# A change to a kernel

A Trainium2 kernel in raw Bass. Each change is traced through the code before it is run; then its result is given, and at the end why.

## The inputs

From the reference program:

~~~python
kernel_name = 'mk_sandwich_d1_jaxref_r4_2120cc'
_drawn_inputs = setup_inputs
def setup_inputs(seed: int=0):
    np.random.seed(seed)
    _w = jnp.asarray
    def _L0_attn_setup():
        import jax, jax.numpy as jnp
        import numpy as np
        DIM = 512
        HIDDEN = 1024
        BATCH = 4
        SEQ = 512
        key = jax.random.key(seed)
        ks = jax.random.split(key, 4)
        scale_in = 1.0 / np.sqrt(DIM)
        scale_out = 1.0 / np.sqrt(HIDDEN)
        return {'x': jax.random.normal(ks[0], (BATCH, SEQ, DIM), dtype=jnp.float32), 'W_in': jax.random.normal(ks[1], (HIDDEN, DIM), dtype=jnp.float32) * scale_in, 'b_in': jnp.zeros((HIDDEN,), dtype=jnp.float32), 'W_out': jax.random.normal(ks[2], (DIM, HIDDEN), dtype=jnp.float32) * scale_out, 'b_out': jnp.zeros((DIM,), dtype=jnp.float32), 'gamma': jnp.ones((HIDDEN,), dtype=jnp.float32), 'beta': jnp.zeros((HIDDEN,), dtype=jnp.float32)}
    _L0_attn_in = _L0_attn_setup()
    def _L0_ffn_setup():
        import jax, jax.numpy as jnp
        import numpy as np
        B, S, H, I = (1, 64, 512, 1536)
        def _quantized_matmul(x, w, scale):
            wq = w.astype(jnp.float8_e4m3fn).astype(x.dtype)
            y = jnp.einsum('bsi,io->bso', x, wq)
            return y * scale
        key = jax.random.key(seed)
        ks = jax.random.split(key, 7)
        return {'x': jax.random.normal(ks[0], (B, S, H), dtype=jnp.float32), 'gate_w': jax.random.normal(ks[1], (H, I), dtype=jnp.float32) * 0.02, 'up_w': jax.random.normal(ks[2], (H, I), dtype=jnp.float32) * 0.02, 'down_w': jax.random.normal(ks[3], (I, H), dtype=jnp.float32) * 0.02, 'gate_scale': jax.random.uniform(ks[4], (I,), dtype=jnp.float32, minval=0.5, maxval=1.5), 'up_scale': jax.random.uniform(ks[5], (I,), dtype=jnp.float32, minval=0.5, maxval=1.5), 'down_scale': jax.random.uniform(ks[6], (H,), dtype=jnp.float32, minval=0.5, maxval=1.5)}
    _L0_ffn_in = _L0_ffn_setup()
    _d = {'L0_attn_x': _L0_attn_in['x'], 'L0_attn_W_in': _L0_attn_in['W_in'], 'L0_attn_b_in': _L0_attn_in['b_in'], 'L0_attn_W_out': _L0_attn_in['W_out'], 'L0_attn_b_out': _L0_attn_in['b_out'], 'L0_attn_gamma': _L0_attn_in['gamma'], 'L0_attn_beta': _L0_attn_in['beta'], 'L0_ffn_gate_w': _L0_ffn_in['gate_w'], 'L0_ffn_up_w': _L0_ffn_in['up_w'], 'L0_ffn_down_w': _L0_ffn_in['down_w'], 'L0_ffn_gate_scale': _L0_ffn_in['gate_scale'], 'L0_ffn_up_scale': _L0_ffn_in['up_scale'], 'L0_ffn_down_scale': _L0_ffn_in['down_scale']}
    _x0 = _d['L0_attn_x']
    _d['L0_attn_x'] = jax.random.normal(jax.random.fold_in(jax.random.key(seed), 1), (2, 1024, 512), dtype=_x0.dtype)
    del _x0
    return _d
def setup_inputs(seed=0):
    import zlib
    import numpy as np
    out = dict(_drawn_inputs(seed))
    spreads = {'L0_attn_b_in': (0.0, 0.1),
     'L0_attn_b_out': (0.0, 0.1),
     'L0_attn_gamma': (1.0, 0.2),
     'L0_attn_beta': (0.0, 0.1)}
    factors = {}
    for name, (base, spread) in spreads.items():
        noise = np.random.default_rng([zlib.crc32(name.encode()), seed]).standard_normal(out[name].shape)
        drawn = base * np.exp(spread * noise) if base else spread * noise
        out[name] = jnp.asarray(drawn.astype(out[name].dtype))
    for name, factor in factors.items():
        out[name] = (out[name] * factor).astype(out[name].dtype)
    return out
~~~

## The kernel

This version passes the check below. Parts that the changes do not touch are left out, as marked.

~~~python
from contextlib import ExitStack
from dataclasses import dataclass, field
import concourse.bass as bass
from concourse import mybir
P = 128
F32 = mybir.dt.float32
F32R = mybir.dt.float32r
I32 = mybir.dt.int32
ALU = mybir.AluOpType
ACT = mybir.ActivationFunctionType
AX_X = mybir.AxisListType.X
LN_EPS = 1e-5
# ... lines 13 to 41 left out
class Timetable:
    def __init__(self, last_step):
        self.jobs = {}
        self.last_step = last_step
        self.tensor_before = None
    def add(self, engine, name, steps, after, rank, two_ports=False, no_ports=False):
        self.jobs[name] = Job(engine, steps, list(after), rank, two_ports, no_ports)
    def tensor(self, name, steps, after, rank=0.0):
        after = list(after)
        if self.tensor_before is not None:
            after.append((self.tensor_before, 0.0))
        self.tensor_before = name
        self.add("tensor", name, steps, after, rank)
    def lay(self):
        open_jobs = {e: [] for e in ENGINE_FREE}
        for name, job in self.jobs.items():
# ... lines 58 to 66 left out
        free = dict(ENGINE_FREE)
        shared_until, pool_until = -60.0, -60.0
        tick = -600
        while len(begin) < len(self.jobs) or running:
# ... lines 71 to 79 left out
            for engine, names in open_jobs.items():
# ... lines 81 to 96 left out
                if engine == "gpsimd" and job.steps > 1 and not job.no_ports and any(
                        self.jobs[v].two_ports and self.jobs[v].ready <= now and self.jobs[v].rank < job.rank
                        for v in open_jobs["vector"]):
# ... lines 100 to 106 stand in the diff
                if engine == "vector" and job.two_ports:
# ... lines 108 to 111 left out
U_STEPS, Y_STEPS, TRANSPOSE_STEPS, GATE_UP_STEPS, DOWN_STEPS, FIRST_U_STEPS, ROUND_STEPS = 7.0, 14.0, 1.0, 3.9, 1.9, 7.4, 2.8
ROOT_STEPS, NORM_STEPS, RESIDUAL_STEPS, LOW_STEPS = 1.7, 2.8, 2.8, 1.6
SIDE_STEPS = 0.95
BEHIND_TENSOR, BEHIND_SIDE, BEHIND_POOL = 1.0, 0.3, 0.5
ISSUE_STEPS, LOAD_STEPS, LOAD_LANDS = 1.0, 1.5, 7.0
# ... lines 117 to 138 stand in the diff
    TH = T // batch
    def side(engine, name, after, rank, steps=SIDE_STEPS, two_ports=False):
        t.add(engine, name, steps, after, rank, two_ports)
    def rank(n, k):
        return 100.0 * n + k
    def pair(*name):
        return [(*name, h) for h in range(2)]
    def norm_x(n, after, k):
        for b in range(batch):
            for h in range(2):
                side("vector", ("x_half", n, b, h), after, k)
            side("vector", ("x_whole", n, b), [(v, 0.0) for v in pair("x_half", n, b)], k)
# ... lines 151 to 170 stand in the diff
        side("vector", ("y_whole", n, b), [(v, 0.0) for v in pair("y_half", n, b)], k)
        side("gpsimd", ("y_root", n, b), [(("y_whole", n, b), 0.2)], k, ROOT_STEPS)
# ... lines 173 to 179 stand in the diff
                side("vector", ("residual", n, b, h), [(("y_norm", n, b, h), 0.2)], k, two_ports=True)
# ... lines 181 to 187 left out
    def transpose_x1(n, b, after, k):
        t.tensor(("t2", n, b), TRANSPOSE_STEPS, [(v, 0.2) for v in pair("r_norm", n, b)] + after, k)
        for h in range(2):
# ... lines 191 to 209 stand in the diff
        if n < LAST:
            side("gpsimd", ("z_norm", n, b), [(("z_root", n, b), 0.0)], k, NORM_STEPS)
            done = [("z_norm", n, b)]
        else:
            for h in range(2):
                side("vector", ("z_norm", n, b, h), [(("z_root", n, b), BEHIND_POOL)], k, two_ports=True)
            done = pair("z_norm", n, b)
        if n < LAST or b < batch - 1:
            side("gpsimd", ("z_add", n, b), [(v, 0.2) for v in done], k, RESIDUAL_STEPS)
        else:
            for h in range(2):
                side("vector", ("z_add", n, b, h), [(v, 0.2) for v in done], k)
    def load(name, after, parts=1):
        t.add("sync", name, ISSUE_STEPS * parts, after, 0.0)
# ... lines 224 to 235 stand in the diff
    def weights():
        before = {}
        def behind(strand, name):
            after = [(before[strand], 0.0)] if strand in before else []
            before[strand] = name
            return after
        for i in range(NP):
# ... lines 243 to 250 left out
            if by_transfer(i):
# ... lines 252 to 257 left out
                t.add("gpsimd", ("settle", i), SETTLE_ISSUE_STEPS,
# ... lines 259 to 264 stand in the diff
                j = bank_before(i)
# ... lines 266 to 271 left out
            for h in range(2):
                side("vector", ("peak", i, h), done(i) + behind("peak", ("peak", i, h)) + [(peaks_from, 0.0)], PEAK_RANK + 0.01 * i)
# ... lines 274 to 279 stand in the diff
    for j in range(KH):
# ... lines 281 to 284 left out
        for jj in range(4):
            side("scalar", ("first_u_copy", q, jj), [(("first_u", q), BEHIND_TENSOR)], 0)
    norm_x(1, x_landed[1], -2)
    for b in range(batch):
# ... lines 289 to 295 stand in the diff
        x_landed[n] = load(("x_load", n), [(("t1", n - 1, b), X_BEHIND if n < 4 else 0.3) for b in range(batch)], parts=batch)
        norm_x(n, x_landed[n], rank(n - 1, 10) if n > 2 else X2)
# ... lines 298 to 358 stand in the diff
        down(LAST, i, rank(NB, 9))
# ... lines 360 to 366 left out
def recurrent_sandwich_kernel(nc, x, w_in_t, w_out_t, b_in, beta, gamma, b_out, gate_w, up_w, down_w,
                              gate_scale, up_scale, down_scale, identity, out):
    batch, seq, dim = x.shape
    hidden = w_in_t.shape[1]
    inner = gate_w.shape[1]
    KD = dim // P
    KH = hidden // P
    KI = inner // P
    T = 128
    NB = seq // T
    LAST = NB - 1
    CH = KH * batch
    RING = 2 * T
    TOK = batch * T
    HALF = dim // 2
    TH = T // batch
    QUADS = KH // 4
    MS = KH // 2
# ... lines 385 to 387 left out
    with ExitStack() as ctx:
        def sb(name, shape, dt=F32):
            return ctx.enter_context(nc.sbuf_tensor(name, shape, dt))
        def ps(name, shape):
            return ctx.enter_context(nc.psum_tensor(name, shape, F32))
        def sem(name):
            return ctx.enter_context(nc.semaphore(name))
        w_in_sb = sb("w_in_sb", [P, KD, hidden])
# ... lines 396 to 402 left out
        cols = sb("cols", [P, 3, KH])
# ... lines 404 to 408 left out
        pieces = []
# ... lines 410 to 417 left out
        NP = len(pieces)
# ... lines 419 to 421 left out
        x_norm_t = sb("x_norm_t", [P, KD, TOK])
        pairs = sb("pairs", [P, RING, CH, 2])
        pairs_by_batch = pairs[:, :, :, :].rearrange("p s (b j) k -> p s b j k", b=batch)
        x_res = [sb(f"x_res{i}", [P, batch, dim]) for i in range(2)]
        y = sb("y", [P, batch, dim])
# ... lines 427 to 433 stand in the diff
        fused_lo = sb("fused_lo", [P, NF, TOK], F32R)
        z = sb("z", [P, batch, dim])
        OWN = 3
        raw_own = sb("raw_own", [P, OWN, dim])
        raw = [raw_own[:, r, :] for r in range(OWN)] + [z[:, b, :] for b in range(batch)] + [
            x_res[1][:, b, :] for b in range(batch)] + [x1_norm[:, b, :] for b in range(batch)]
        EARLY_RAW, LATE_RAW, EARLY = len(raw), len(raw) - 2 * batch, GATE_UP_PIECES
        raw_of = [i % EARLY_RAW if i < EARLY else (i - EARLY) % LATE_RAW for i in range(NP)]
        raw_use = [raw_of[:i].count(raw_of[i]) for i in range(NP)]
        def raw_before(i):
            return max((j for j in range(i) if raw_of[j] == raw_of[i]), default=None)
        NR = 4
        rounders_own = sb("rounders", [P, NR, dim], F32R)
        rounders = [rounders_own[:, r, :] for r in range(NR)] + [
            x1_lo[:, b * KD // 2:(b + 1) * KD // 2, :].rearrange("p k t -> p (k t)") for b in range(batch)]
        rounder_of = [i % len(rounders) if i < EARLY else (i - EARLY) % NR for i in range(NP)]
# ... lines 450 to 455 left out
        norms = sb("norms", [P, 10, batch])
# ... lines 457 to 470 stand in the diff
            return max((j for j in bank_of if j < i and bank_of[j] == bank_of[i]), default=None)
# ... lines 472 to 474 left out
        s_w_in_in = [sem(f"s_w_in_in{m}") for m in range(MS)]
        s_w_out_in = sem("s_w_out_in")
        s_ident_in = sem("s_ident_in")
        s_raw_in = [sem(f"s_raw_in{r}") for r in range(EARLY_RAW)]
# ... lines 479 to 483 left out
        s_cleared = sem("s_cleared")
        s_bias = sem("s_bias")
# ... lines 486 to 488 left out
        s_peak = sem("s_peak")
# ... lines 490 to 495 stand in the diff
        s_blank = sem("s_blank")
# ... lines 497 to 504 left out
        s_x_norm_t = sem("s_x_norm_t")
# ... lines 506 to 513 stand in the diff
        s_x1 = sem("s_x1")
# ... lines 515 to 520 left out
        s_fused = sem("s_fused")
# ... lines 522 to 541 left out
        def z_normed(tile):
# ... lines 543 to 562 stand in the diff
            return max(i for i in range(EARLY) if raw_of[i] == r)
        def last_in_rounder(r):
            return max(i for i in range(NP) if rounder_of[i] == r)
        def last_rounded_in(bank):
            return tensor_pieces(max(i for i in bank_of if bank_of[i] == bank) + 1)
        at = timetable(NB, T, batch, KH, KI, NP, raw_before, bank_before, rounder_before, PEAKS_FROM)
# ... lines 569 to 577 left out
        def _(eng):
# ... lines 579 to 603 left out
            def load_late():
# ... lines 605 to 609 left out
                for j in range(KH):
# ... lines 611 to 617 stand in the diff
                if n >= 2:
                    eng.wait_ge(s_out_ready, batch * (n - 1))
                for b in range(batch):
                    eng.dma_start(x_res[n % 2][b:P:batch, :, :], x_blocks[n][b]).then_inc(s_x_res_in, 16)
# ... lines 622 to 640 left out
        def _(eng):
# ... lines 642 to 647 left out
            def transpose_x():
                for n in range(NB):
# ... lines 650 to 661 stand in the diff
                            ins = eng.transpose(bank[:, k * P:(k + 1) * P], x_in[:, b, k * P:(k + 1) * P],
                                                ident[:, :])
                        ins.then_inc(s_t1, 1)
            def project_first_u():
                for m in range(MS):
                    yield HEAD + FIRST["first_u"][m]
                    if m == 0:
                        eng.wait_ge(s_x_norm_t, 1)
# ... lines 670 to 677 left out
                for quad in range(QUADS):
# ... lines 679 to 681 left out
                    eng.wait_ge(s_first_u, quad + 1)
# ... lines 683 to 688 left out
                    ins.then_inc(s_u_psum, 1)
            def project_u():
# ... lines 691 to 712 stand in the diff
                for n in range(NB):
                    for b in range(batch):
                        for part in range(4):
                            yield at["y", n, b, part]
# ... lines 717 to 725 stand in the diff
                                    eng.wait_ge(s_x1_lo, batch * (LAST - 1) + b + 1)
                            for j in range(2 * part, 2 * part + 2):
                                ins = eng.matmul(wide[b][:, :],
# ... lines 729 to 731 left out
                        ins.then_inc(s_y_psum, 1)
            def transpose_x1():
                for n in range(NB):
                    for b in range(batch):
                        yield at["t2", n, b]
# ... lines 737 to 743 stand in the diff
                            eng.wait_ge(s_y_copied, 2 * (tile + 1))
                        for k in range(KD):
                            ins = eng.transpose(x1_bank(n, b)[:, k * P:(k + 1) * P], x1_norm[:, b, k * P:(k + 1) * P],
                                                ident[:, :])
                        ins.then_inc(s_t2, 1)
            def gate_up_products():
                for p in range(NB):
                    for i in range(KI):
# ... lines 752 to 754 left out
                            eng.wait_ge(s_x1_lo, batch * (p + 1))
# ... lines 756 to 767 stand in the diff
                                    ins = eng.matmul(gate_up[g][:, v, :], w_q[:, k, i * P:(i + 1) * P],
                                                     part[:, k, :], start=(k == 0 and part is x1_hi),
                                                     stop=(k == KD - 1 and part is x1_lo))
                        ins.then_inc(s_gate_up, 1)
            def down_products():
                for p in range(NB):
                    for i in range(KI):
# ... lines 775 to 781 left out
                        for b in range(batch):
# ... lines 783 to 791 left out
                            if i == KI - 1:
                                ins.then_inc(s_z_psum, 1)
                        if i < KI - 1:
                            ins.then_inc(s_down, 1)
            def round_weights():
                for i in bank_of:
# ... lines 798 to 800 left out
                        eng.wait_ge(s_signed_ident, 2)
# ... lines 802 to 809 stand in the diff
                               ).then_inc(s_rounded, 1)
# ... lines 811 to 813 left out
        def _(eng):
            def clear():
# ... lines 816 to 844 stand in the diff
            def whole_stats(w, tile):
# ... lines 846 to 1030 left out
        def _(eng):
            def warm_up():
# ... lines 1033 to 1035 left out
                eng.wait_ge(s_bias, 1)
# ... lines 1037 to 1041 left out
            def copy_x():
                for n in range(NB):
# ... lines 1044 to 1054 stand in the diff
                        ins.then_inc(s_x_norm_t, 1)
            def copy_first_u():
                parts = [(0, m, wide[m], 2) for m in range(MS)] + [(1, quad, wide[quad], 4) for quad in range(QUADS)]
                for part, (g, m, bank, columns) in enumerate(parts):
                    for jj in range(columns):
                        yield HEAD + FIRST["first_u_copy"][m] + jj if g == 0 else at["first_u_copy", m, jj]
                        j = columns * m + jj
                        if jj == 0:
                            eng.wait_ge(s_u_psum, part + 1)
# ... lines 1064 to 1067 left out
                                ACT.Identity, bias=u_bias[:, j:j + 1])
                    ins.then_inc(s_first_u, 1)
# ... lines 1070 to 1088 stand in the diff
                for t in range(NB * T):
# ... lines 1090 to 1097 stand in the diff
                        for h in range(2):
# ... lines 1099 to 1149 left out
        def _(eng):
            def prepare():
                yield HEAD
                eng.memset(minus_half[:, :], -0.5).then_inc(s_minus_half, 1)
                eng.wait_ge(s_minus_half, 1)
# ... lines 1155 to 1192 left out
            def low_parts():
                for p in range(NB):
                    for i in range(KI):
                        yield at["low", p, i]
                        f = i % NF
                        eng.wait_ge(s_fused_hi, KI * p + i + 1)
                        eng.tensor_tensor(fused_lo[:, f, :], fused[:, f, :],
                                          fused_hi[:, f, :].bitcast(F32), ALU.subtract).then_inc(s_fused_lo, 1)
            def add_constants():
                for i in range(NP):
                    if not by_transfer(i):
                        continue
                    yield at["add", i]
                    eng.wait_ge(s_raw_in[raw_of[i]], 16 * (raw_use[i] + 1))
                    eng.wait_ge(s_constant, i + 1)
                    eng.dma_start(raw[raw_of[i]], rounders[rounder_of[i]].bitcast(F32),
                                  accum_op=ALU.add).then_inc(s_summed[raw_of[i]], 16)
            def settle_weights():
                for i in range(NP):
                    if not by_transfer(i):
                        continue
                    yield at["settle", i]
# ... lines 1215 to 1221 stand in the diff
            weave(*strands)
# ... lines 1223 to 1255 left out
~~~

## The check

Each version is built for the chip and then run in the instruction-level simulator with its race detector on. The run must end, and the outputs must be finite and agree with the reference within bounds. A version can fail by a data race, a semaphore race, a deadlock, NaN or inf, wrong values, a read of memory that it has not written, or a refusal by the build. The simulator fills memory that was never written with NaN and refuses most reads of bytes that still belong to an earlier tile.

## Change 1, to the kernel above

~~~diff
--- before.py
+++ after.py
@@ -100,7 +100,10 @@
                     continue
                 names.remove(name)
                 begin[name] = now
-                free[engine] = now + job.steps
+                steps = job.steps
+                if engine not in ("vector", "scalar") and 0 <= now < self.last_step:
+                    steps *= PACE
+                free[engine] = now + steps
                 running.append((free[engine], name))
                 if engine == "gpsimd" and not job.no_ports:
                     pool_until = free[engine]
@@ -117,22 +120,39 @@
 ADD_ISSUE_STEPS, SETTLE_ISSUE_STEPS, SUM_STEPS, SUM_LANDS = 2.2, 1.9, 3.0, 6.0
 ENGINE_FREE = {"tensor": -4.0, "vector": -18.0, "scalar": -1.5, "gpsimd": -20.0, "sync": -24.0, "dma": -9.5}
 LAG = 3
+NG, NF = 2, 3
+PACE = 1.05
 DOWN_RANK, NEGATE_RANK, ISSUE_RANK, PEAK_RANK, FIRST_X1_RANK = 20.0, 0.0, -2.0, 150.0, -4.0
-Y_AT_CHUNK = (3, 10)
-LATE_Y_AT_CHUNK = {0: (4, 12), 1: (4, 11), 5: (2, 8), 6: (3, 11)}
+FIRST_Y_AT_CHUNK = 4
+BETWEEN = {
+    1: {1: "y023", 8: "y1", 10: "x0 x1", 12: "u0", 14: "u1", 15: "u2 t0 u3 t1 Y001"},
+    2: {1: "y023", 7: "y1", 9: "x0 x1", 10: "u0", 12: "u1", 14: "u2", 15: "u3 t0 t1 Y0"},
+    3: {5: "y1", 7: "x0 x1", 8: "u0", 9: "u1", 11: "u2", 14: "u3", 15: "Y001 t0 t1 Y023"},
+    4: {3: "y101", 4: "y123", 6: "x0 x1", 7: "u0", 8: "u1", 9: "u2", 10: "u3", 14: "Y001", 15: "Y023 t0 t1 Y1"},
+    5: {12: "t0", 13: "t1", 14: "Y001", 15: "Y023"},
+    6: {4: "y1", 12: "t0 t1"},
+}
 GATE_UP_PIECES = 24
 TENSOR_FIRST = 16
 X2 = -1.2
 X_BEHIND = 8.0
-PEAKS_FROM = 60.0
+PEAKS_FROM = 120.0
 WARM_PRODUCTS = 4
+POOL_PIECES = (5, 7, 11, 15, 19, 23, 25, 27)
+ADD_STEPS, LIFT_RANK = 2.7, 0.0
 W_OUT_FROM, W_OUT_EVERY = 8.0, 6.0
 def by_transfer(i):
     return i >= 28 or i in (9, 13, 17, 21)
+def by_pool(i):
+    return i in POOL_PIECES
+def pool_pieces(i):
+    return sum(by_pool(k) for k in range(i))
+def by_tensor(i):
+    return not by_transfer(i) and not by_pool(i)
 def transfer_pieces(i):
     return sum(by_transfer(k) for k in range(i))
 def tensor_pieces(i):
-    return i - transfer_pieces(i)
+    return sum(by_tensor(k) for k in range(i))
 def timetable(NB, T, batch, KH, KI, NP, raw_before, bank_before, rounder_before, peaks_from):
     t = Timetable(NB * T)
     LAST = NB - 1
@@ -151,20 +171,27 @@
             side("gpsimd", ("x_root", n, b), [(("x_whole", n, b), 0.2)], k, ROOT_STEPS)
             side("gpsimd", ("x_norm", n, b), [(("x_root", n, b), 0.0)], k, NORM_STEPS)
     def transpose_x(n, b, k):
-        t.tensor(("t1", n, b), TRANSPOSE_STEPS, [(("x_norm", n, b), 0.2)], k)
+        after = [(v, 0.2) for v in pair("y_copy", n - 2, b)] if n >= 4 else []
+        if n == 3:
+            after = [(("fuse", 0, KI - NG + b), 0.2)]
+        t.tensor(("t1", n, b), TRANSPOSE_STEPS, [(("x_norm", n, b), 0.2)] + after, k)
         for h in range(2):
             side("scalar", ("t1_copy", n, b, h), [(("t1", n, b), 0.5)], k)
     def project_u(n, m, k):
-            after = [((*("t1_copy", n, b), h), 0.2) for b in range(batch) for h in range(2)]
+            g = m // 2
+            after = [(v, 0.2) for v in pair("t1_copy", n, g)]
             if m >= 2:
                 after += [(("u_copy", n, m - 2, q), 0.2) for q in range(4)]
             t.tensor(("u", n, m), U_STEPS, after, k)
+            free = [((n - 2) * T + TH * (g + 1), 1.0)] if n > 1 else []
             for q in range(4):
-                side("scalar", ("u_copy", n, m, q), [(("u", n, m), BEHIND_TENSOR)], k)
-    def project_y(n, b, k):
-        for part in range(4):
+                side("scalar", ("u_copy", n, m, q), [(("u", n, m), BEHIND_TENSOR)] + free, k)
+    def project_y(n, b, k, parts=range(4)):
+        for part in parts:
             t.tensor(("y", n, b, part), Y_STEPS / 4,
                      [(T * n + TH * (b + 1), 0.5)] + (w_out_landed + rows_landed if (n, b) == (0, 0) else []), k)
+        if 3 not in parts:
+            return
         for h in range(2):
             side("vector", ("y_copy", n, b, h), [(("y", n, b, 3), BEHIND_TENSOR)], k)
             side("vector", ("y_half", n, b, h), [(("y_copy", n, b, h), 0.0)], k)
@@ -173,7 +200,8 @@
         for h in range(2):
             side("vector", ("y_norm", n, b, h), [(("y_root", n, b), BEHIND_POOL)], k, two_ports=True)
         if n < LAST or b < batch - 1:
-            side("gpsimd", ("residual", n, b), [(v, 0.2) for v in pair("y_norm", n, b)], k, RESIDUAL_STEPS)
+            side("gpsimd", ("residual", n, b),
+                 [(v, 0.2) for v in pair("y_norm", n, b)] + [(("landed", "x_res", n), LOAD_LANDS)], k, RESIDUAL_STEPS)
             summed = [("residual", n, b)] * 2
         else:
             for h in range(2):
@@ -191,19 +219,19 @@
             side("scalar", ("x1_high", n, b, h), [(("t2", n, b), 0.5)], k)
             side("vector", ("x1_low", n, b, h), [(("t2", n, b), 0.5)] + [(v, 0.4) for v in pair("x1_high", n, b)], k)
     def gate_up(p, i, after, k):
-        if KI * p + i >= 3:
-            after = after + [(("fuse", *divmod(KI * p + i - 3, KI)), 0.1)]
+        if KI * p + i >= NG:
+            after = after + [(("fuse", *divmod(KI * p + i - NG, KI)), 0.1)]
         t.tensor(("gate_up", p, i), GATE_UP_STEPS, after, k)
         side("scalar", ("gate", p, i), [(("gate_up", p, i), BEHIND_TENSOR)], k)
         side("vector", ("fuse", p, i), [(("gate", p, i), BEHIND_SIDE)], k)
-        before = [(("down", *divmod(KI * p + i - 3, KI)), 0.1)] if KI * p + i >= 3 else []
+        before = [(("down", *divmod(KI * p + i - NF, KI)), 0.1)] if KI * p + i >= NF else []
         side("scalar", ("high", p, i), [(("fuse", p, i), BEHIND_SIDE)] + before, k)
         side("gpsimd", ("low", p, i), [(("high", p, i), 0.1)], k, LOW_STEPS)
     def down(p, i, k, after=()):
         t.tensor(("down", p, i), DOWN_STEPS, [(("low", p, i), 0.1), *after], k)
-    def norm_z(n, b, after, k):
+    def norm_z(n, b, after, k, k_copy=None):
         for h in range(2):
-            side("vector", ("z_copy", n, b, h), [(after, BEHIND_TENSOR)], k)
+            side("vector", ("z_copy", n, b, h), [(after, BEHIND_TENSOR)], k if k_copy is None else k_copy)
             side("vector", ("z_half", n, b, h), [(("z_copy", n, b, h), 0.0)], k)
         side("vector", ("z_whole", n, b), [(v, 0.0) for v in pair("z_half", n, b)], k)
         side("gpsimd", ("z_root", n, b), [(("z_whole", n, b), 0.2)], k, ROOT_STEPS)
@@ -224,12 +252,18 @@
         t.add("dma", ("landed", *name), LOAD_STEPS * parts, [(name, 0.0)], 0.0)
         return [(("landed", *name), LOAD_LANDS)]
     def done(i):
+        if by_pool(i):
+            return [(("drop", i), 0.3)]
         return [(("settled", i), SUM_LANDS)] if by_transfer(i) else [(v, 0.2) for v in pair("take", i)]
     def read(i):
+        if by_pool(i):
+            return [(("drop", i), 0.3)]
         return [(("settled", i), SUM_LANDS)] if by_transfer(i) else [(("round", i), 0.3)]
     def unrounded(i):
         if by_transfer(i):
             return [(("summed", i), SUM_LANDS)] + [(v, 0.2) for v in pair("negate", i)]
+        if by_pool(i):
+            return [(("drop", i), 0.3)]
         return [(("round", i), 0.3)]
     def converted(pieces):
         return [v for i in pieces for v in done(i)]
@@ -259,6 +293,10 @@
                       [(("summed", i), SUM_LANDS)] + [(v, 0.2) for v in pair("negate", i)]
                       + behind("settle", ("settle", i)), ISSUE_RANK, no_ports=True)
                 t.add("dma", ("settled", i), SUM_STEPS, [(("settle", i), 0.0)], 0.0)
+            elif by_pool(i):
+                side("gpsimd", ("lift", i), [(("constant", i), 0.3)] + behind("lift", ("drop", i)), LIFT_RANK + 0.01 * i,
+                     ADD_STEPS)
+                side("gpsimd", ("drop", i), [(("lift", i), 0.1)], LIFT_RANK + 0.01 * i, ADD_STEPS)
             else:
                 k = -1 + 0.01 * i if i < TENSOR_FIRST else 98 + 0.01 * i
                 after = [(("constant", i), 0.2)] + behind("round", ("round", i))
@@ -274,6 +312,8 @@
         for step in range(4):
             after = [(v, 0.0) for v in pair("peak", NP - 1)] if step == 0 else [(("guard", step - 1), 0.0)]
             side("vector", ("guard", step), after + (done(NP - 1) if step == 3 else []), PEAK_RANK)
+    for n in range(2):
+        load(("x_res", n), [(T * n + 40.0, 0.0)], parts=batch)
     x_landed = {1: load(("x_load", 1), [(-18.0, 0.0)], parts=batch)}
     rows_landed = load(("rows",), [(2.0, 0.0)], parts=3)
     w_out_landed = []
@@ -289,7 +329,7 @@
         transpose_x(1, b, -1.5)
     for m in range(2):
         project_u(1, m, 3)
-    project_y(0, 0, 60)
+    project_y(0, 0, -4.5)
     for m in range(2, KH // 2):
         project_u(1, m, 3)
     def next_x(n):
@@ -298,61 +338,83 @@
     next_x(2)
     for b in range(batch):
         transpose_x(2, b, rank(1, 0))
+    project_u(2, 0, 3.5)
+    project_u(2, 1, 3.5)
     project_y(0, 1, -5)
-    project_u(2, 0, rank(1, 4))
-    project_u(2, 1, rank(1, 4))
     def split_next(p, tiles):
         for b in tiles:
             if p == 0:
-                scaled = [(("take", i, h), 0.1) for i in range(NP) if not by_transfer(i) for h in range(2)]
+                scaled = [(("take", i, h), 0.1) for i in range(NP) if by_tensor(i) for h in range(2)]
             elif p < LAST - 1:
                 scaled = [((*("z_copy", p - 1, b), h), 0.1) for h in range(2)]
             else:
                 scaled = [(("y_copy", p, b, h), 0.1) for h in range(2)]
-            transpose_x1(p, b, scaled, rank(p + 1, 5) if p > 0 else FIRST_X1_RANK)
+            transpose_x1(p, b, scaled, rank(p, 6) if p > 1 else rank(p + 1, 5) if p > 0 else FIRST_X1_RANK)
+    def lay_first(p, n):
+        for m in range(2, KH // 2):
+            split_next(0, [m - 2])
+            project_u(n, m, rank(n - 1, 4))
+        next_x(n + 1)
+        low = [(v, 0.2) for b in range(batch) for v in pair("x1_low", p, b)]
+        for i in range(KI):
+            after = list(low) if i == 0 else []
+            if i % 4 == 0:
+                after += converted(range(2 * i, 2 * i + 8))
+            if i == 2:
+                after += converted(i for i in range(NP) if by_tensor(i))
+            if i == FIRST_Y_AT_CHUNK:
+                project_y(p + 1, 0, rank(n - 1, 6))
+            gate_up(p, i, after, rank(n - 1, 7) + 0.1 * i)
+            if i >= LAG:
+                down(p, i - LAG, rank(n - 1, 7) + 0.1 * i, after=converted([GATE_UP_PIECES + i - LAG]))
+        project_y(p + 1, 1, rank(n - 1, 6))
+        for i in range(KI - LAG, KI):
+            if i == KI - LAG:
+                for b in range(batch):
+                    transpose_x(3, b, rank(n, 0))
+            if i == KI - 1:
+                project_u(3, 0, rank(n, 4))
+            down(p, i, rank(n - 1, 9), after=converted([GATE_UP_PIECES + i]))
+        project_u(3, 1, rank(n, 4))
+        split_next(1, [0])
+        project_u(3, 2, rank(n, 4))
+        split_next(1, [1])
+        project_u(3, 3, rank(n, 4))
+        project_y(2, 0, rank(n, 6), [0, 1])
+    def lay_between(p, item):
+        kind, number = item[0], int(item[1])
+        parts = [int(c) for c in item[2:]] or range(4)
+        if kind == "y":
+            project_y(p + 1, number, rank(p + 1, 8), parts)
+        elif kind == "Y":
+            project_y(p + 2, number, rank(p + 2, 6), parts)
+        elif kind == "x":
+            transpose_x(p + 3, number, rank(p + 1, 0))
+        elif kind == "u":
+            project_u(p + 3, number, rank(p + 1, 4))
+        elif kind == "t":
+            split_next(p + 1, [number])
+    lay_first(0, 2)
     for p in range(LAST):
         n = p + 2
+        if p > 0:
+            if n + 1 <= LAST:
+                next_x(n + 1)
+            for i in range(KI + LAG + 1):
+                for item in BETWEEN[p].get(i, "").split():
+                    lay_between(p, item)
+                if i < KI:
+                    low = [(v, 0.2) for b in range(batch) for v in pair("x1_low", p, b)] if i == 0 else []
+                    gate_up(p, i, low, rank(n - 1, 4.5) + 0.01 * i)
+                if LAG <= i < KI + LAG:
+                    down(p, i - LAG, rank(n - 1, 7 if i < KI else 9) + 0.1 * i)
+        for b in range(batch):
+            norm_z(p, b, ("down", p, KI - 1), rank(n - 1, 20) if p > 0 else rank(n, 30), rank(n - 1, 5) if p > 0 else None)
         if n <= LAST:
-            for m in range(2 if p == 0 else 1, KH // 2):
-                if m == 2:
-                    split_next(p, range(batch) if p > 0 else [0])
-                if m == 3 and p == 0:
-                    split_next(p, [1])
-                project_u(n, m, rank(n - 1, 4))
-        if n + 1 <= LAST:
-            next_x(n + 1)
-        low = [((*("x1_low", p, b), h), 0.2) for b in range(batch) for h in range(2)]
-        for i in range(KI):
-            after = list(low) if i == 0 else []
-            if p == 0 and i % 4 == 0:
-                after += converted(range(2 * i, 2 * i + 8))
-            if p == 0 and i == 2:
-                after += converted(i for i in range(NP) if not by_transfer(i))
-            for b in range(batch):
-                if i == LATE_Y_AT_CHUNK.get(p, Y_AT_CHUNK)[b]:
-                    project_y(p + 1, b, rank(n - 1, 6))
-            gate_up(p, i, after, rank(n - 1, 7) + 0.1 * i)
-            if i >= LAG:
-                down(p, i - LAG, rank(n - 1, 7) + 0.1 * i, after=converted([GATE_UP_PIECES + i - LAG]) if p == 0 else ())
-        for i in range(KI - LAG, KI):
-            if i == KI - LAG and KI == LATE_Y_AT_CHUNK.get(p, Y_AT_CHUNK)[1]:
-                project_y(p + 1, 1, rank(n - 1, 6))
-            if n + 1 <= LAST and i == KI - LAG:
-                for b in range(batch):
-                    transpose_x(n + 1, b, rank(n, 0))
-            if n + 1 <= LAST and i == KI - 1:
-                project_u(n + 1, 0, rank(n, 4))
-            if p == LAST - 2 and i == KI - 1:
-                split_next(p + 1, range(batch))
-            if p == LAST - 1 and i == KI - LAG + 1:
-                split_next(LAST, [0])
-            down(p, i, rank(n - 1, 9), after=converted([GATE_UP_PIECES + i]) if p == 0 else ())
-        for b in range(batch):
-            norm_z(p, b, ("down", p, KI - 1), rank(n, 30))
-    split_next(LAST, [batch - 1])
+            load(("x_res", n), [(("z_add", p, b), 0.2) for b in range(batch)], parts=batch)
     for i in range(KI):
         low = [((*("x1_low", LAST, b), h), 0.2) for b in range(batch) for h in range(2)] if i == 0 else []
-        gate_up(LAST, i, low, rank(NB, 7) + 0.1 * i)
+        gate_up(LAST, i, low, rank(LAST, 4.5) + 0.01 * i)
         if i >= LAG:
             down(LAST, i - LAG, rank(NB, 7) + 0.1 * i)
     for i in range(KI - LAG, KI):
@@ -427,7 +489,6 @@
         x1_norm = sb("x1_norm", [P, batch, dim])
         x1_hi = sb("x1_hi", [P, KD, TOK], F32R)
         x1_lo = sb("x1_lo", [P, KD, TOK], F32R)
-        NF = 3
         gated = sb("gated", [P, NF, TOK])
         fused = sb("fused", [P, NF, TOK])
         fused_hi = sb("fused_hi", [P, NF, TOK], F32R)
@@ -457,14 +518,13 @@
         var_eps = {w: norms[:, i, :] for i, w in enumerate("xyrz")}
         rstd = {w: norms[:, 4 + i, :] for i, w in enumerate("xyrz")}
         minus_mean = {w: norms[:, 8 + i, :] for i, w in enumerate("xz")}
-        recur = ps("recur", [P, 2, CH, 2])
-        preact = recur[:, 0, :, :]
-        factors = recur[:, 1, :, :]
+        recur = [ps(f"recur{b}", [P, 2, KH, 2]) for b in range(batch)]
+        preact = [recur[b][:, 0, :, :] for b in range(batch)]
+        factors = [recur[b][:, 1, :, :] for b in range(batch)]
         wide = [ps(f"wide{i}", [P, 512]) for i in range(4)]
-        NG = 3
         gate_up = [ps(f"gate_up{i}", [P, 2, TOK]) for i in range(NG)]
-        round_banks = [gate_up[NG - 1][:, :, :].rearrange("p v t -> p (v t)"), wide[2][:, :], wide[3][:, :]]
-        bank_of = {i: tensor_pieces(i) % len(round_banks) for i in range(NP) if not by_transfer(i)}
+        round_banks = [wide[2 + b][:, :] for b in range(batch)]
+        bank_of = {i: tensor_pieces(i) % len(round_banks) for i in range(NP) if by_tensor(i)}
         def sums_into_raw(i):
             return sum(by_transfer(j) and raw_of[j] == raw_of[i] for j in range(i + 1))
         def bank_before(i):
@@ -490,6 +550,8 @@
         s_constant = sem("s_constant")
         s_rounded = sem("s_rounded")
         s_taken = sem("s_taken")
+        s_lifted = sem("s_lifted")
+        s_dropped = sem("s_dropped")
         s_summed = [sem(f"s_summed{r}") for r in range(EARLY_RAW)]
         s_settled = [sem(f"s_settled{r}") for r in range(EARLY_RAW)]
         s_negated = sem("s_negated")
@@ -506,8 +568,8 @@
         s_u_psum = sem("s_u_psum")
         s_u_rows = sem("s_u_rows")
         s_first_u = sem("s_first_u")
-        s_preact = sem("s_preact")
-        s_state = sem("s_state")
+        s_preact = [sem(f"s_preact{b}") for b in range(batch)]
+        s_state = [sem(f"s_state{b}") for b in range(batch)]
         s_y_psum = sem("s_y_psum")
         s_y_copied = sem("s_y_copied")
         s_y_norm = sem("s_y_norm")
@@ -543,20 +605,28 @@
             return tile + 1 if tile < batch * LAST else 2 * (tile + 1) - batch * LAST
         def x1_bank(n, b):
             return wide[b] if n >= LAST - 1 else wide[2 + b]
+        def x_bank(n, b):
+            return wide[b][:, :] if n >= 4 else gate_up[b][:, :, :].rearrange("p v t -> p (v t)")
         def wait_rounded(eng, i):
             if by_transfer(i):
                 eng.wait_ge(s_settled[raw_of[i]], 16 * sums_into_raw(i))
+            elif by_pool(i):
+                eng.wait_ge(s_dropped, pool_pieces(i + 1))
             else:
                 eng.wait_ge(s_taken, 2 * tensor_pieces(i + 1))
         def wait_raw_read(eng, i):
             if by_transfer(i):
                 eng.wait_ge(s_settled[raw_of[i]], 16 * sums_into_raw(i))
+            elif by_pool(i):
+                eng.wait_ge(s_dropped, pool_pieces(i + 1))
             else:
                 eng.wait_ge(s_rounded, tensor_pieces(i + 1))
         def wait_constant_read(eng, i):
             if by_transfer(i):
                 eng.wait_ge(s_summed[raw_of[i]], 16 * sums_into_raw(i))
                 eng.wait_ge(s_negated, 2 * transfer_pieces(i + 1))
+            elif by_pool(i):
+                eng.wait_ge(s_dropped, pool_pieces(i + 1))
             else:
                 eng.wait_ge(s_rounded, tensor_pieces(i + 1))
         def last_in_raw(r):
@@ -611,7 +681,7 @@
                     yield at["w_out", j]
                     eng.dma_start(w_out_sb[:, j, :], w_out_t[j * P:(j + 1) * P, :]).then_inc(s_w_out_in, 16)
             def load_residual(n):
-                yield T * n + 40.0
+                yield at["x_res", n]
                 if n == 1:
                     for b in range(batch):
                         wait_raw_read(eng, last_in_raw(OWN + batch + b))
@@ -650,12 +720,14 @@
                     for b in range(batch):
                         yield at["t1", n, b]
                         tile = n * batch + b
-                        bank = gate_up[b][:, :, :].rearrange("p v t -> p (v t)")
+                        bank = x_bank(n, b)
                         if tile == 0:
                             eng.wait_ge(s_ident_in, 16)
                         eng.wait_ge(s_x_norm, x_normed(tile))
-                        if n >= 3:
-                            eng.wait_ge(s_fused, KI * (n - 2) - (NG - b) + 1)
+                        if n >= 4:
+                            eng.wait_ge(s_y_copied, 2 * (batch * (n - 2) + b + 1))
+                        elif n == 3:
+                            eng.wait_ge(s_fused, KI - NG + b + 1)
                         elif n > 0:
                             eng.wait_ge(s_x_norm_t, batch * (n - 1) + b + 1)
                         for k in range(KD):
@@ -691,22 +763,24 @@
                 for n in range(1, NB):
                     for m in range(MS):
                         yield at["u", n, m]
-                        bank = m % 2
-                        if m == 0:
-                            eng.wait_ge(s_x_norm_t, batch * (n + 1))
+                        g, bank = divmod(m, QUADS)
+                        if bank == 0:
+                            eng.wait_ge(s_x_norm_t, batch * n + g + 1)
                         if m >= 2:
                             eng.wait_ge(s_u_rows, MS * (n - 1) + m - 1)
                         elif n == 1:
                             eng.wait_ge(s_first_u, MS + bank + 1)
-                        else:
+                        elif n == 2 and bank == 1:
+                            eng.wait_ge(s_u_rows, MS)
+                        elif n <= 3:
                             eng.wait_ge(s_y_copied, 2 * (batch * (n - 2) + bank + 1))
-                        if n == 1 and m == 2:
-                            eng.wait_ge(s_y_copied, 2)
-                        for jj in range(2):
-                            j = 2 * m + jj
+                        if (n, m) in ((1, 2), (2, 3)):
+                            eng.wait_ge(s_y_copied, 2 * n)
+                        for jj in range(4):
+                            j = 4 * bank + jj
                             for k in range(KD):
-                                ins = eng.matmul(wide[bank][:, jj * TOK:(jj + 1) * TOK],
-                                                 w_in_sb[:, k, j * P:(j + 1) * P], x_norm_t[:, k, :],
+                                ins = eng.matmul(wide[bank][:, jj * P:(jj + 1) * P],
+                                                 w_in_sb[:, k, j * P:(j + 1) * P], x_norm_t[:, k, g * P:(g + 1) * P],
                                                  start=(k == 0), stop=(k == KD - 1))
                         ins.then_inc(s_u_psum, 1)
             def project_y():
@@ -717,9 +791,12 @@
                             if part == 0:
                                 if n == 0 and b == 0:
                                     eng.wait_ge(s_w_out_in, 16 * KH)
-                                eng.wait_ge(s_state, n * T + (b + 1) * TH)
+                                for c in range(batch):
+                                    eng.wait_ge(s_state[c], n * T + (b + 1) * TH)
                                 if n == 0 and b == 0:
                                     eng.wait_ge(s_u_rows, 1)
+                                elif n == 0:
+                                    eng.wait_ge(s_u_rows, MS + 2)
                                 elif n < LAST:
                                     eng.wait_ge(s_u_rows, MS * n + 2 + b + 1)
                                 else:
@@ -737,7 +814,7 @@
                         tile = n * batch + b
                         eng.wait_ge(s_x1_norm, 2 * (tile + 1))
                         if n == 0:
-                            eng.wait_ge(s_taken, 2 * last_rounded_in(1 + b))
+                            eng.wait_ge(s_taken, 2 * last_rounded_in(b))
                         elif n < LAST - 1:
                             eng.wait_ge(s_z_scaled, 2 * (tile - batch + 1))
                         else:
@@ -756,12 +833,10 @@
                         if p == 0 and i % 4 == 0:
                             for piece in range(2 * i, 2 * i + 8):
                                 wait_rounded(eng, piece)
-                        if i < batch and p < LAST - 1:
+                        if i < NG and p < 2:
                             eng.wait_ge(s_x_norm_t, batch * (p + 2) + i + 1)
-                        elif chunk >= NG:
+                        else:
                             eng.wait_ge(s_fused, chunk - NG + 1)
-                        else:
-                            eng.wait_ge(s_taken, 2 * last_rounded_in(0))
                         for v, w_q in enumerate((gate_q, up_q)):
                             for k in range(KD):
                                 for part in (x1_hi, x1_lo):
@@ -802,8 +877,8 @@
                     eng.wait_ge(s_constant, i + 1)
                     if before is not None:
                         eng.wait_ge(s_taken, 2 * tensor_pieces(before + 1))
-                    elif bank_of[i] > 0:
-                        eng.wait_ge(s_first_u, 2 + bank_of[i])
+                    else:
+                        eng.wait_ge(s_first_u, 3 + bank_of[i])
                     eng.matmul(bank, ident[:, :], raw[raw_of[i]], start=True, stop=False)
                     eng.matmul(bank, signed_ident[:, 0, :], rounders[rounder_of[i]], start=False, stop=False)
                     eng.matmul(bank, signed_ident[:, 1, :], rounders[rounder_of[i]], start=False, stop=True
@@ -816,29 +891,32 @@
                 yield HEAD
                 eng.memset(warm[:, :], 0.0).then_inc(s_warm, 1)
                 eng.memset(fused[:, 0:2, :], 0.0).then_inc(s_blank, 1)
-                eng.memset(factors, 0.0).then_inc(s_cleared, 1)
+                for b in range(batch):
+                    eng.memset(factors[b], 0.0).then_inc(s_cleared, 1)
                 eng.memset(pairs[:, RING - 1, :, 0], 0.0).then_inc(s_cleared, 1)
             def prepare_bias():
                 yield HEAD + 3
                 eng.wait_ge(s_small_in, 48)
                 eng.tensor_tensor(u_bias[:, :], cols[:, 0, :], cols[:, 1, :], ALU.add).then_inc(s_bias, 1)
-                eng.wait_ge(s_cleared, 2)
+                eng.wait_ge(s_cleared, batch + 1)
                 for b in range(batch):
-                    eng.tensor_copy(factors[:, b * KH:(b + 1) * KH, 1], cols[:, 2, :]).then_inc(s_bias, 1)
+                    eng.tensor_copy(factors[b][:, :, 1], cols[:, 2, :]).then_inc(s_bias, 1)
             def recurrence():
                 for t in range(NB * T):
                     yield t - 0.01
                     if t < T and t % TH == 0:
                         eng.wait_ge(s_first_u, MS + QUADS * (t // TH))
-                    elif t % T == 0:
-                        eng.wait_ge(s_u_rows, MS * (t // T))
-                    if t == 0:
-                        eng.wait_ge(s_bias, 1 + batch)
-                    else:
-                        eng.wait_ge(s_state, t)
-                    eng.tensor_tensor_scan(preact.rearrange("p c k -> p (c k)"), factors.rearrange("p c k -> p (c k)"),
-                                           pairs[:, (t - 1) % RING, :, :].rearrange("p c k -> p (c k)"), 0.0,
-                                           ALU.mult, ALU.add).then_inc(s_preact, 1)
+                    elif t % TH == 0:
+                        eng.wait_ge(s_u_rows, QUADS * ((t - T) // TH + 1))
+                    for b in range(batch):
+                        if t == 0:
+                            eng.wait_ge(s_bias, 1 + batch)
+                        else:
+                            eng.wait_ge(s_state[b], t)
+                        eng.tensor_tensor_scan(preact[b].rearrange("p c k -> p (c k)"),
+                                               factors[b].rearrange("p c k -> p (c k)"),
+                                               pairs[:, (t - 1) % RING, b * KH:(b + 1) * KH, :].rearrange(
+                                                   "p c k -> p (c k)"), 0.0, ALU.mult, ALU.add).then_inc(s_preact[b], 1)
             def half_stats(w, src, tile, h):
                 b = tile % batch
                 eng.bn_stats(stats[w][:, b, h, :], src[:, b, halves(h)]).then_inc(s_stats[w], 1)
@@ -1044,11 +1122,13 @@
                     for b in range(batch):
                         for h in range(2):
                             yield at["t1_copy", n, b, h]
-                            bank = gate_up[b][:, :, :].rearrange("p v t -> p (v t)")
+                            bank = x_bank(n, b)
                             if h == 0:
                                 eng.wait_ge(s_t1, n * batch + b + 1)
-                                if b == 0 and n > 0:
-                                    eng.wait_ge(s_u_psum, MS * n + QUADS)
+                                if n == 1:
+                                    eng.wait_ge(s_u_psum, MS + QUADS * b)
+                                elif n > 1:
+                                    eng.wait_ge(s_u_psum, MS * (n - 1) + QUADS * (b + 2))
                             ks = slice(h * KD // 2, (h + 1) * KD // 2)
                             ins = eng.copy(x_norm_t[:, ks, b * P:(b + 1) * P],
                                            bank[:, halves(h)].rearrange("p (k t) -> p k t", t=P))
@@ -1070,19 +1150,20 @@
             def copy_u():
                 for n in range(1, NB):
                     for m in range(MS):
-                        for q in range(2 * batch):
-                            yield at["u_copy", n, m, q]
-                            jj, g = divmod(q, batch)
-                            j = 2 * m + jj
-                            if q == 0:
+                        g, bank = divmod(m, QUADS)
+                        for jj in range(4):
+                            yield at["u_copy", n, m, jj]
+                            j = 4 * bank + jj
+                            if jj == 0:
                                 eng.wait_ge(s_u_psum, MS * n + QUADS + m + 1)
-                                if m == 0 and n > 1:
-                                    eng.wait_ge(s_preact, (n - 1) * T)
+                                if bank == 0 and n > 1:
+                                    for c in range(batch):
+                                        eng.wait_ge(s_preact[c], (n - 2) * T + (g + 1) * TH)
                             for first, count, slots in input_slots(n * T + g * TH, n * T + (g + 1) * TH):
-                                at_bank = jj * TOK + g * P + first * batch
+                                at_bank = jj * P + first * batch
                                 ins = eng.activation(
                                     pairs_by_batch[:, slots, :, j, 1].rearrange("p s b -> p (s b)"),
-                                    wide[m % 2][:, at_bank:at_bank + count * batch], ACT.Identity,
+                                    wide[bank][:, at_bank:at_bank + count * batch], ACT.Identity,
                                     bias=u_bias[:, j:j + 1])
                         ins.then_inc(s_u_rows, 1)
             def recurrence():
@@ -1090,8 +1171,10 @@
                     yield t - 0.01
                     if t % TH == 0 and t >= RING:
                         eng.wait_ge(s_y_psum, (t - RING) // TH + 1)
-                    eng.wait_ge(s_preact, t + 1)
-                    eng.activation(pairs[:, t % RING, :, 0], preact[:, :, 1], ACT.Tanh).then_inc(s_state, 1)
+                    for b in range(batch):
+                        eng.wait_ge(s_preact[b], t + 1)
+                        eng.activation(pairs[:, t % RING, b * KH:(b + 1) * KH, 0], preact[b][:, :, 1],
+                                       ACT.Tanh).then_inc(s_state[b], 1)
             def high_x1():
                 for n in range(NB):
                     for b in range(batch):
@@ -1215,7 +1298,20 @@
                     eng.wait_ge(s_negated, 2 * transfer_pieces(i + 1))
                     eng.wait_ge(s_summed[raw_of[i]], 16 * sums_into_raw(i))
                     eng.dma_start(pieces[i][1], raw[raw_of[i]], accum_op=ALU.add).then_inc(s_settled[raw_of[i]], 16)
-            strands = [prepare(), low_parts(), add_constants(), settle_weights()]
+            def round_pieces():
+                for i in range(NP):
+                    if not by_pool(i):
+                        continue
+                    yield at["lift", i]
+                    eng.wait_ge(s_raw_in[raw_of[i]], 16 * (raw_use[i] + 1))
+                    eng.wait_ge(s_constant, i + 1)
+                    eng.tensor_tensor(raw[raw_of[i]], raw[raw_of[i]], rounders[rounder_of[i]].bitcast(F32),
+                                      ALU.add).then_inc(s_lifted, 1)
+                    yield at["drop", i]
+                    eng.wait_ge(s_lifted, pool_pieces(i + 1))
+                    eng.tensor_tensor(pieces[i][1], raw[raw_of[i]], rounders[rounder_of[i]].bitcast(F32),
+                                      ALU.subtract).then_inc(s_dropped, 1)
+            strands = [prepare(), low_parts(), round_pieces(), add_constants(), settle_weights()]
             for b in range(batch):
                 strands += [roots("x", b, "x_root"), roots("y", b, "y_root"), roots("r", b, "r_root"),
                             roots("z", b, "z_root"), normalize_x(b), normalize_z(b), add_residual(b), add_x1(b)]
~~~

### Trace

1. Diff, hunk by hunk.
 - `lay`: non-vector, non-scalar jobs are lengthened by `PACE`.
 - Constants: `NG, NF = 2, 3`, `BETWEEN`, `POOL_PIECES`; `tensor_pieces` is redefined.
 - Timetable: dependencies change for `t1`, `u`, `u_copy`, `gate_up`, `residual` and `x_res`. Jobs `lift` and `drop` appear, and the tensor order is relaid by `lay_first` and `lay_between`.
 - PSUM: `recur` is split per batch, `gate_up` goes from 3 to 2 banks, and `round_banks` becomes `wide[2]`, `wide[3]`.
 - Semaphores: `s_lifted` and `s_dropped` are new; `s_preact` and `s_state` become lists.
 - `x_bank`: `wide[b]` for n >= 4, `gate_up[b]` before.
 - `project_u` and `copy_u`: time half g = m//2, columns 4*bank+jj, new waits.
 - `project_y`, `transpose_x1`, `gate_up_products`, `round_weights`, `recurrence`, `copy_x`: waits change. `round_pieces` is new on GpSimd.

2. Sizes. batch=2, KD=4, KH=8, KI=12, T=128, TH=64, NB=8, LAST=7, MS=4, QUADS=2. PSUM banks: 2 recur + 4 wide + 2 gate_up = 8. `recur[b]` holds 32 fp32. It fits if each tensor takes its own bank, as the old 1+4+3 did.

3. Recurrence. Can the scan of one batch collide with the tanh of the other? They use different `recur` banks. Within a bank, scan t waits `s_state[b] >= t` and tanh t waits `s_preact[b] >= t + 1`, so they alternate. `s_cleared` gets 2+1 = 3 = `batch + 1`. `s_bias` gets 1+2 = `1 + batch`. The first pair element has factor 0, so each 16-channel scan splits cleanly into two 8-channel scans.

4. Input rows. `u(n,m)` is increment 6+4(n-1)+m+1 of `s_u_psum`, equal to `MS * n + QUADS + m + 1`. Scan t=128 waits `s_u_rows >= 2`, which is u(1,0) and u(1,1), all eight j of half 0; t=192 waits 4. Overwriting `pairs` for n=2, g=0 waits `s_preact[c] >= 64`, the last scan of those slots. Both agree.

5. x_norm_t reuse. n=2, b=0 waits `s_u_psum >= 8` (first half of u(1) read); b=1 waits 10. n=1 waits 4 and 6. These cover every reader.

6. Early `wide` reuse. Tensor order: u(1,0), u(1,1), y(0,0), u(1,2), u(1,3), t1(2,0), t1(2,1), u(2,0), u(2,1), y(0,1), t2(0,0), u(2,2), t2(0,1), u(2,3). u(1,2) waits `s_y_copied >= 2`. u(2,1) waits `s_u_rows >= 4`. y(0,1) waits 6. u(2,3) waits `s_y_copied >= 4`. u(2,0) waits only `s_y_copied >= 2` and `s_x_norm_t >= 5`: is the copy of u(1,2) covered? Its four copies become ready before t1(2,0) runs and have rank 3 against 100. If ranks act as their use suggests, ScalarE issues them before that x copy, and its queue is strict FIFO. Covered through that order.

7. gate_up banks. t1(3,b) waits `s_fused >= 11 + b`, chunk 10+b, which used bank b. gate_up(1,i<2) waits `s_x_norm_t >= 7 + i`. gate_up(0,i<2) waits 5+i. Later chunks wait for chunk-2. Covered.

8. GpSimd pieces. `lift` waits for the raw load and the constant; `drop` waits `s_lifted`; readers wait `s_dropped`. Operands are SBUF only. `rounders` keeps its constant until `wait_constant_read`. Rounding banks are guarded by `3 + bank_of[i]`: first-u parts 2 and 3 are counts 3 and 4.

9. Split y groups. y(2,0)[0,1] then gate_up(1,0) then y(2,0)[2,3]: nothing else enters `wide[0]` between. For y(5,0), t2(4,0) and t2(4,1) come between, but `x1_bank` is `wide[2 + b]` there. y(6,0) and y(7,0) have only down products or nothing between; their destination lines are left out.

10. Late `wide` reuse, n >= 4. t1(n,b) now writes `wide[b]` after `s_y_copied >= 2 * (batch * (n - 2) + b + 1)`. Then u(n,0) writes `wide[0]` and waits `s_x_norm_t >= 2n+1`: tile (n,0) is copied out. u(n,1) has g=0, bank=1. `if bank == 0` is false, `if m >= 2` is false, n is not 1 or 2, and `elif n <= 3` is false. It waits on nothing. Yet `wide[1]` holds t1(n,1), read by `copy_x` for tile (n,1), whose completion is `s_x_norm_t = 2n+2`. The old code waited `batch * (n + 1)` at m=0, covering both tiles.

11. Does another TensorE wait order it indirectly? n=4 (p=1): t1 at i=10, u(4,1) at i=14. down(1,10) before it needs high(1,10), which ScalarE issues after the copy of t1(4,1) (rank 200 against about 204.6). Covered. n=5 (p=2): t1 at i=9, u(5,1) at i=12. gate_up(2,11) waits fuse(2,9), which follows gate(2,9), later than the copy on ScalarE. Covered.

12. n=6 (p=3): `7: "x0 x1", 8: "u0", 9: "u1"`. Order: gate_up(3,6), down(3,3), t1(6,0), t1(6,1), gate_up(3,7), down(3,4), u(6,0), gate_up(3,8), down(3,5), u(6,1). Waits after t1(6,1): fuse(3,5), low(3,4), `s_x_norm_t >= 13`, fuse(3,6), low(3,5). gate_up(3,6) ends about two steps before t1(6,0) starts, so gate(3,6) is ready well before the second tile's copies, and fuse(3,6) follows promptly. high(3,5) is older still. Tile 13's copy comes after tile 12's on ScalarE. None of these waits implies that `s_x_norm_t` reached 14.

13. n=7 (p=4): t1 at 6, u0 at 7, u1 at 8: the same gap. The timetable's `after` for `u` also names only `pair("t1_copy", n, g)` with g=0, so nothing there supplies the order. In time, u(6,1) starts nearly 20 steps after t1(6,1), so values would probably survive; the missing edge is what remains. The Trainium skill's "PSUM — Partial Sum Buffer" page asks for a semaphore guard per bank and quadrant between TensorE writes and ScalarE reads.

14. Residual loads. `x_res` n waits `s_out_ready >= 2(n-1)` and is now laid after z_add(n-2,b). Consistent, no cycle seen.

15. Weighing. Recurrence, rows, gate_up banks and the GpSimd pieces close. What stays open is u(6,1), and then u(7,1), writing `wide[1]` with no order against the ScalarE copy of x tile (n,1). The hidden part of `lay` could still place the copies so that an indirect edge exists, which leaves some doubt. A data race on PSUM bank `wide[1]` is the forecast.

Verdict before the run: it fails with a data race (chance of passing: 30 in 100).

### Result

The version failed with a data race.

~~~text
PsumBankConflict: PSUM bank conflict (core 0): PE WRITE(wide1) and the earlier Activation READ(wide1) both use PSUM bank 3, partitions 0-31, and nothing orders them: the earlier instruction is Activation instruction #1660 and engine PE is only synchronized with Activation instructions through #1654.
Prior Instruction I-12047 : ACT TensorCopy out=[dt.float32@x_norm_t_set+640:[[1024, 128], [256, 2], [1, 128]]] in=[dt.float32@wide1_set+256:[[512, 128], [1, 256]]]  update:S[s_x_norm_t]++1
Current Instruction I-2002 :  PE Matmult out=[dt.float32@wide1_set:[[512, 128], [1, 128]]] in=[dt.float32@x_norm_t_set:[[1024, 128], [1, 128]], dt.float32@w_in_sb_set+512:[[4096, 128], [1, 128]]] start_tensor_calc=True stop_tensor_calc=False tile_size=(128, 128) tile_position=(0, 0) 
~~~

## Trying a fix

Steps 10, 12 and 13 found this. PE's write to `wide1` with `w_in_sb+512` is `u(n,1)`; Activation #1660 copies the second half of x tile (n,1), while PE knows Activation only through #1654. A repair supplies `s_x_norm_t` at 2n+2 before that write.

~~~diff
--- before.py
+++ after.py
@@ -183,4 +183,6 @@
             if m >= 2:
                 after += [(("u_copy", n, m - 2, q), 0.2) for q in range(4)]
+            if n >= 4 and m == 1:
+                after += [(v, 0.2) for v in pair("t1_copy", n, 1)]
             t.tensor(("u", n, m), U_STEPS, after, k)
             free = [((n - 2) * T + TH * (g + 1), 1.0)] if n > 1 else []
@@ -775,4 +777,6 @@
                         elif n <= 3:
                             eng.wait_ge(s_y_copied, 2 * (batch * (n - 2) + bank + 1))
+                        elif bank > 0:
+                            eng.wait_ge(s_x_norm_t, batch * n + bank + 1)
                         if (n, m) in ((1, 2), (2, 3)):
                             eng.wait_ge(s_y_copied, 2 * n)
~~~

For n from 4 to 7, `u(n,1)` now waits until both halves of tile (n,1) have left `wide[1]`. No cycle arises: that copy needs only t1(n,1) and u(n-1,3), both earlier on PE, and the next increment needs `s_u_psum` from u(n,1). The timetable names the same edge. The new risk is a shifted timetable; the larger one is a later race over left-out lines, hidden by this stop, so a pass is likely but not sure. Chance of passing: 77 in 100.

The patched version passed the check.

The pass confirms the missing order: with the wait of `s_x_norm_t` at 2n+2 the conflict is gone. The patch cures the fault, though the patched version was not run on a chip. It gives up only the overlap of `u(n,1)` with the copy out of `wide[1]`, and keeps the rest of the change. By the code the wait makes the order and the timetable edge only lays the jobs to match. The wait at m=0 could have been raised instead.

## Why change 1 failed

The deciding rule is the checker's, printed in the message: an access to a PSUM bank needs an order against another engine's earlier access to the same bank and partitions, here even at other columns: the printed write covers columns 0 to 127 and the printed read 256 to 511. Formerly x transposes used `gate_up[b]`, and m=0 waited `batch * (n + 1)`, which covered both tiles.

On a chip the order is missing too. The PSUM page makes overlap in one bank and quadrant a `PSUM_COLLISION` with wrong data. Whether the accesses overlap in practice was not run; by the planned lengths u(6,1) starts about 20 steps after t1(6,1).

The trace in hindsight. The forecast was right, by the right cause. Step 10 decided it, and steps 11 to 13 separated n=4 and n=5, covered indirectly, from n=6 and n=7. The message does not name the block; likely it is n=6, the first that no other TensorE wait covers.

Step 6 rested on ranks acting as supposed; the patched version passed with the waits of u(2,0) unchanged, which agrees with it. Step 15 left doubt over the hidden part of `lay`; the race removes that doubt for the copy of tile (n,1). Step 9 rested on unseen destinations of the down products and did not list the split groups y(3,0) and y(5,1); step 8's "SBUF only" rested on the unseen definition of `pieces`. No second fault showed in the patched version's run.

To carry over. When a buffer moves to PSUM banks shared with another user and waits are split per bank, walk every branch of the next writer for each bank and block number. Check that each is ordered after the last reader of that very bank, by a wait of its own or through other waits, as with n=4 and n=5 here.
